# A change to a kernel

A Trainium2 kernel in raw Bass. Each change is traced through the code before it is run; then its result is given, and at the end why.

## The inputs

From the reference program:

~~~python
kernel_name = 'mk_gnn_ffn_d1_gnn_r8_321a0a'
~~~

The reference program's inputs, by name, type and shape:

~~~text
x: float32 [6250, 512]
src: int32 [106250]
dst: int32 [106250]
L0_gnn_W_self: float32 [512, 512]
L0_gnn_b_self: float32 [512]
L0_gnn_W_neigh: float32 [512, 512]
L0_gnn_gamma: float32 [512]
L0_gnn_beta: float32 [512]
L0_gnn_alpha: float32 []
L0_ffn_gate_weight: float32 [16, 512]
L0_ffn_w1: float32 [16, 256, 512]
L0_ffn_w2: float32 [16, 512, 256]
~~~

## The kernel

This version passes the check below. Parts that the changes do not touch are left out, as marked.

~~~python
import concourse.bass as bass
from concourse import mybir
from contextlib import ExitStack
P = 128
N, D, EXPERTS, FF = 6250, 512, 16, 256
EDGES = 106250
CHUNKS = D // P
TILES = -(-N // P)
TAIL = N - (TILES - 1) * P
HALF = 4
UNROLL = 2 * HALF
ROUNDS = (TILES - 1) // UNROLL
EDGE_TILES = -(-EDGES // P)
EDGE_CHUNKS = -(-EDGE_TILES // P)
# ... lines 15 to 20 left out
CAP = (TILES + 1) * P
DUMMY = EXPERTS * CAP
# ... lines 23 to 27 left out
def ready(i):
    return CREDIT + i + 1
def reuse(i, ring):
    return CREDIT - ring + i + 1
def masks(q, n):
    return HALF * q + n
class Count:
    def __init__(self, eng, sem, start):
        self.eng, self.sem, self.start, self.n = eng, sem, start, 0
    def link(self, ins):
        ins.then_inc(self.sem, 1)
        self.n += 1
        self.eng.wait_ge(self.sem, self.start + self.n)
# ... lines 41 to 46 stand in the diff
    f32, f16, bf16, i32 = mybir.dt.float32, mybir.dt.float16, mybir.dt.bfloat16, mybir.dt.int32
    ALU = mybir.AluOpType
    ACT = mybir.ActivationFunctionType
    X = mybir.AxisListType.X
    ds = bass.ds
    ctx = ExitStack()
    with ctx:
        def sem(name):
            return ctx.enter_context(nc.semaphore(name))
        def sems(name, n):
            return [sem(f"{name}{i}") for i in range(n)]
# ... lines 58 to 61 left out
        resid_d = nc.dram_tensor("resid_d", [TILES * P, D], f32).ap()
        bucket = nc.dram_tensor("bucket", [DUMMY + P, 2 * D], f16).ap()
        w1_parts = nc.dram_tensor("w1_parts", [EXPERTS * P, CHUNKS * 2 * FF], f16).ap()
        agg = sb("agg", [P, TILES, D + 1])
# ... lines 66 to 73 left out
        identh = sb("identh", [P, P], f16)
        identb = sb("identb", [P, P], bf16)
        ones = sb("ones", [P, P])
        before = sb("before", [P, EXPERTS + 1])
# ... lines 78 to 96 left out
        gs = sb("gs", [P, 2, UNROLL])
        gb = sb("gb", [P, 2, UNROLL])
# ... lines 99 to 101 left out
        WORK = 18320
        work = sb("work", [P, WORK])
        place = [0]
        def cut(words, start=None):
            if start is not None:
                place[0] = start
            a = place[0]
            place[0] += words
            assert place[0] <= WORK, place[0]
            return work[:, a:a + words]
# ... lines 112 to 146 left out
        stage = cut(CHUNKS * FF).rearrange("p (c n) -> p c n", c=CHUNKS)
        staged = cut(CHUNKS * FF).bitcast(f16).rearrange("p (c a n) -> p c a n", c=CHUNKS, a=2)
        wst = cut((2 * D + EXPERTS) * CHUNKS)
        ws, wn, gw = (wst[:, a * CHUNKS:b * CHUNKS].rearrange("p (c n) -> p c n", c=CHUNKS)
                      for a, b in ((0, D), (D, 2 * D), (2 * D, 2 * D + EXPERTS)))
        bself = cut(D)
# ... lines 153 to 166 stand in the diff
            return cut(GE).rearrange("p (b e) -> p b e", b=HALF)
        logit, cand, logit2, spot, prod, pickf = small(), small(), small(), small(), small(), small()
        lead = cut(HALF)
        row = cut(4 * HALF).bitcast(i32).rearrange("p (h k b) -> p h k b", h=2, k=2)
        rowf = cut(2 * HALF).rearrange("p (k b) -> p k b", k=2)
        mask = cut(GE // 2).bitcast(bf16).rearrange("p (b e) -> p b e", b=HALF)
        run = cut((HALF + 1) * EXPERTS // 2).bitcast(bf16).rearrange("p (b e) -> p b e", b=HALF + 1)
        w1 = cut(CHUNKS * EXPERTS * FF, 0).bitcast(f16).rearrange("p (e c a n) -> p e c a n", e=EXPERTS, c=CHUNKS, a=2)
        W1E = CHUNKS * FF
        EARLY = D_AT // W1E
# ... lines 177 to 196 left out
        after = old[:, STACKED:STACKED + 4 * 448].bitcast(f32)
# ... lines 198 to 203 left out
        ps = ctx.enter_context(nc.psum_tensor("ps", [P, 8, 512], f32))
        def bank16(b, dt=f16):
            return ps[:, b, :].bitcast(dt)
        s_const, s_zero, s_edge, s_pad = sem("s_const"), sem("s_zero"), sem("s_edge"), sem("s_pad")
        a_x, a_st = sems("a_x", UNROLL), sems("a_st", UNROLL)
# ... lines 209 to 214 left out
        c_g = sems("c_g", BODY)
# ... lines 216 to 218 left out
        d_s, d_r = sems("d_s", 2), sems("d_r", 2)
        d_inv, d_sc, d_t, d_hi, d_lo, d_mm, d_h = [sem(f"d_{n}") for n in ("inv", "sc", "t", "hi", "lo", "mm", "h")]
        d_stat, d_hn, d_gm, d_bt, d_pr, d_lk, d_x1 = [sem(f"d_{n}") for n in ("stat", "hn", "gm", "bt", "pr", "lk", "x1")]
        d_x2, d_x2l, d_t2, d_xt = [sem(f"d_{n}") for n in ("x2", "x2l", "t2", "xt")]
        d_lg, d_mask, d_pos, d_row = [sem(f"d_{n}") for n in ("lg", "mask", "pos", "row")]
        d_sc1, d_sc2 = sems("d_sc1", HALF), sems("d_sc2", HALF)
        e_w1 = sem("e_w1")
        e_cnt, e_n, e_base, e_reach, e_list, e_done, e_fill = [sem(f"e_{n}") for n in
                                                               ("cnt", "n", "base", "reach", "list", "done", "fill")]
        f_x = sems("f_x", RING)
        f_t, f_xt, f_mm, f_hid, f_hot, f_acc, f_end = [sem(f"f_{n}") for n in
                                                      ("t", "xt", "mm", "hid", "hot", "acc", "end")]
        g_w2 = sems("g_w2", 4)
# ... lines 232 to 235 left out
        v_link, r_link, k_link, p_link, q_link = sem("v_link"), sem("r_link"), sem("k_link"), sem("p_link"), sem("q_link")
        def rounds(eng, body):
            with eng.Fori(0, ROUNDS) as it:
                body(it, UNROLL, P)
            body(ROUNDS, 1, TAIL)
        def halves(it, n, rows):
# ... lines 242 to 256 stand in the diff
            with eng.Fori(EXPERTS, 2 * EXPERTS) as it:
                body(it, P, "split")
            with eng.Fori(2 * EXPERTS, TILES - 1) as it:
                body(it, P, None)
            body(TILES - 1, TAIL, None)
            with eng.Fori(TILES, STEP_ROUNDS) as it:
                body(it, 0, None)
        def chunks16(a, rows):
            return a.rearrange("p (a c n) -> p a c n", a=2, c=CHUNKS)[:, :, :, 0:rows]
        block = ctx.enter_context(nc.Block())
        @block.sync
        def _(sp):
            full = (EDGE_CHUNKS - 1) * P * P
            rows_left = (EDGES - full) // P
            rest = EDGES - full - rows_left * P
            for a, t in ((src, srci), (dst, dsti)):
                sp.dma_start(t[:, 0:EDGE_CHUNKS - 1, :],
                             a[0:full].rearrange("(c p e) -> p c e", p=P, e=P)).then_inc(s_edge, 16)
            sp.wait_ge(s_pad, 2)
            for a, t in ((src, srci), (dst, dsti)):
                sp.dma_start(t[0:rows_left, EDGE_CHUNKS - 1, :],
                             a[full:full + rows_left * P].rearrange("(p e) -> p e", e=P)).then_inc(s_edge, 16)
                sp.dma_start(t[rows_left:rows_left + 1, EDGE_CHUNKS - 1, 0:rest],
                             a[full + rows_left * P:EDGES].rearrange("(p e) -> p e", p=1)).then_inc(s_edge, 16)
            def load_x(it, b, rows):
                i = UNROLL * it + b
                sp.wait_ge(a_norm, reuse(i, UNROLL))
                sp.dma_start(xin[0:rows, b, :], x[ds(i * P, rows), :]).then_inc(a_x[b], 16)
            def store_table(it, b, rows):
                i = UNROLL * it + b
                sp.wait_ge(a_lo, ready(i))
# ... lines 288 to 307 left out
            for b in range(UNROLL):
                sp.wait_ge(a_st[b], 16 * (1 + ROUNDS + (b == 0)))
            def side(it, rows, w1_turn):
# ... lines 311 to 326 left out
                sp.dma_start(resid_d[ds(i * P, rows), :], cr[0:rows, :]).then_inc(c_rs, 16)
# ... lines 328 to 336 left out
            sp.wait_ge(v_st, 16 * (EXPERTS + 1))
            sp.wait_ge(d_inv, 1)
# ... lines 339 to 365 stand in the diff
                sp.wait_ge(d_sc1[b], 16 * (1 + LAST + (b == 0)))
                sp.wait_ge(d_sc2[b], 16 * (1 + LAST + (b == 0)))
            load_w1(EARLY, EXPERTS)
            sp.wait_ge(e_n, 1)
            zeros = zero[:, :].bitcast(f16)
            for e in range(EXPERTS):
                at = sp.value_load(fillrow[0:1, e:e + 1], min_val=e * CAP, max_val=e * CAP + N)
                sp.dma_start(bucket[ds(at, P), :], zeros).then_inc(e_fill, 16)
            sp.wait_ge(e_fill, 16 * EXPERTS)
            sp.wait_ge(e_done, 1)
            with sp.Fori(0, SLOTS // RING) as it:
                for b in range(RING):
                    k = RING * it + b
                    at = sp.value_load(rowk[0:1, ds(k, 1)], min_val=0, max_val=DUMMY)
                    sp.wait_ge(f_t, k + 1)
                    sp.dma_start(xf[:, b, :], bucket[ds(at, P), :]).then_inc(f_x[b], 16)
# ... lines 382 to 384 left out
            def store_out(it, n, rows):
                for b in range(n):
                    i = UNROLL * it + b
                    sp.wait_ge(g_x, ready(i))
                    sp.dma_start(out[ds(i * P, rows), :], agg[0:rows, ds(i, 1), 0:D]).then_inc(g_out, 16)
# ... lines 390 to 392 left out
        def _(pool):
# ... lines 394 to 422 left out
            pool.memset(agg[:, DIRTY:TILES, :], 0.0).then_inc(s_zero, 1)
            for s in (a_lo, d_gm, d_bt, d_x2l):
                pool.sem_inc(s, CREDIT)
            def low(it, n, rows):
                for b in range(n):
                    i = UNROLL * it + b
                    pool.wait_ge(a_norm, ready(i))
                    pool.tensor_tensor(tb[0:rows, b, D:2 * D], xs[0:rows, b % HALF, :], tb[0:rows, b, 0:D],
                                       ALU.subtract).then_inc(a_lo, 1)
            rounds(pool, low)
            for b in range(UNROLL):
                pool.wait_ge(a_st[b], 16 * (1 + ROUNDS + (b == 0)))
            pool.wait_ge(w_lo, 1)
            def gathers(it, rows, w1_turn):
                for s in range(BODY):
# ... lines 438 to 440 left out
                    pool.nop(nofuse=True)
                    pool.indirect_dma_start(
                        out=gathered[s], out_offset=None, in_=table[:, :],
                        in_offset=bass.IndirectOffsetOnAxis(ap=idxb[:, s:s + 1], axis=0)).then_inc(c_g[s], 16)
            with pool.Fori(0, STEP_ROUNDS) as it:
                gathers(it, 0, None)
            share = P // (2 * HALF)
# ... lines 448 to 483 stand in the diff
            for k, pickd in enumerate((first, second)):
                last = pool.tensor_tensor(mixw[:, k, :, :], pickd[:, :, :], wide(k), ALU.mult)
            lq = Count(pool, q_link, 0)
            lq.link(last)
            pool.tensor_tensor(mixw[:, 0, :, :], mixw[:, 0, :, :], mixw[:, 1, :, :], ALU.add).then_inc(g_mixw, 1)
        @block.scalar
        def _(act):
# ... lines 491 to 494 left out
            def norm(it, n, rows):
                for part in halves(it, n, rows):
                    act.wait_ge(a_stat, part.q + 1)
                    for m in range(part.n):
                        b = part.par * HALF + m
                        i = part.tile(m)
                        act.wait_ge(a_x[b], 16 * (it + 1))
                        act.wait_ge(a_lo, reuse(i, HALF))
                        act.activation(xs[0:rows, m, :], xin[0:rows, b, :], ACT.Identity,
                                       bias=gb[0:rows, 0, b:b + 1], scale=gs[0:rows, 0, b:b + 1])
                        act.wait_ge(a_st[b], 16 * (it + 1))
                        act.activation(tb[0:rows, b, 0:D], xin[0:rows, b, :], ACT.Identity,
                                       bias=gb[0:rows, 0, b:b + 1], scale=gs[0:rows, 0, b:b + 1]).then_inc(a_norm, 1)
# ... lines 508 to 515 left out
            def index_copy(q, h):
                act.copy(idxb[:, h * SHALF:(h + 1) * SHALF], idx_all[:, ds(SHALF * q, SHALF)]).then_inc(c_idx, 1)
            def side(it, rows, w1_turn):
                next_indices(it, 0)
                if w1_turn == "split":
# ... lines 521 to 523 left out
                    act.activation(staged[:, :, 0, :], stage[:, :, :], ACT.Copy, scale=wscale[:, 3:4]).then_inc(v_hi, 1)
# ... lines 525 to 531 left out
                act.activation(cxn[0:rows, :], cx[0:rows, :], ACT.Identity, bias=nmr[0:rows, ds(i, 1)],
                               scale=rstd[0:rows, ds(i, 1)]).then_inc(c_xn, 1)
                act.wait_ge(c_t, i + 2)
                act.wait_ge(c_mm, i + 1)
                act.copy(cxt[:, :, :, 0:rows], chunks16(bank16(4), rows)).then_inc(c_xt, 1)
                next_indices(it, 1)
            for b in range(UNROLL):
                act.wait_ge(a_st[b], 16 * (1 + ROUNDS + (b == 0)))
            act.wait_ge(a_norm, ready(TILES - 1))
# ... lines 541 to 543 left out
            act.activation(wsp[:, 0, :, :], ws[:, :, :], ACT.Copy, scale=wscale[:, 0:1])
            act.activation(wnp[:, 0, :, :], wn[:, :, :], ACT.Copy, scale=wscale[:, 1:2])
# ... lines 546 to 617 stand in the diff
            with act.Fori(0, SLOTS // RING) as it:
                for b in range(RING):
# ... lines 620 to 622 left out
                    act.activation(hid[:, b, :], ps[:, 3 + b, 0:FF], ACT.Silu, scale=wscale[:, 7:8]).then_inc(f_hid, 1)
            act.wait_ge(g_tr, 1)
            act.copy(es2[:, 0:2 * EXPERTS], ps[:, 7, 0:2 * EXPERTS]).then_inc(g_trs, 1)
            def mix(it, n, rows):
                for b in range(n):
                    i = UNROLL * it + b
                    act.wait_ge(g_rt, ready(i))
                    act.wait_ge(g_o, reuse(i, 2))
                    act.copy(mixt[:, b % 2, 0:rows], ps[:, 1 + b % 2, 0:rows]).then_inc(g_rts, 1)
            rounds(act, mix)
        @block.tensor
        def _(pe):
# ... lines 635 to 642 left out
            NJ = TILES - 1
            pe.wait_ge(s_const, 2)
            pe.wait_ge(b_cmp, 1)
            for c in range(EDGE_CHUNKS):
                last = pe.matmul(ps[0:NJ, 6, 0:1], passed[:, c, :], ones[:, 0:1], start=c == 0,
                                 stop=c == EDGE_CHUNKS - 1)
            last.then_inc(b_cnt, 1)
            pe.wait_ge(b_later, 1)
            H = STEPS // 2
            for h in range(2):
                last = pe.matmul(ps[:, h, 0:H], ones[0:NJ, :], later[0:NJ, h * H:(h + 1) * H], start=True, stop=True)
            last.then_inc(b_jb, 1)
            for c in range(EDGE_CHUNKS):
                pe.wait_ge(b_hit, c + 1)
                for t, bank in ((srcf, 2), (dstf, 4)):
                    for h in range(2):
                        last = pe.matmul(ps[:, bank + h, 0:H], t[:, c, :], hit[:, c % 2, h * H:(h + 1) * H],
# ... lines 660 to 668 left out
            def split_mm(to, left, right, n):
                last = None
                for c in range(n):
                    for a, w in ((0, 0), (0, 1), (1, 0)):
                        last = pe.matmul(to, left(a, c), right(w, c), start=c == 0 and a == 0 and w == 0,
                                         stop=c == n - 1 and a == 1)
                return last
            def step(it, s):
                k = BODY * it + s
                b, h = s % SHALF, s // SHALF
                r = 2 * (s % 2)
                if b == 0:
                    pe.wait_ge(c_hot, 2 * it + h + 1)
                pe.wait_ge(c_g[s], 16 * (it + 1))
                pe.wait_ge(c_sum, k + 1)
                oh = hot[:, h, b, :]
                pe.matmul(ps[:, r, :], oh, gathered[s][:, 0:D], start=True, stop=False)
                pe.matmul(ps[:, r, :], oh, gathered[s][:, D:2 * D], start=False, stop=True)
                pe.matmul(ps[:, r + 1, 0:1], oh, onesh[:, :], start=True, stop=True).then_inc(c_step, 1)
            def side_turn(i, rows):
                pe.wait_ge(c_xp, 16 * (i + 1))
                pe.wait_ge(c_xt, i + 1)
                for k in range(2 * CHUNKS):
                    last = pe.transpose(bank16(4)[:, k * P:k * P + rows], cxp[0:rows, k * P:(k + 1) * P], identh[0:rows, 0:rows])
                last.then_inc(c_t, 1)
            def side_project(i, rows):
                pe.wait_ge(c_xt, i + 2)
                pe.wait_ge(c_s, i + 1)
                split_mm(ps[0:rows, 5, :], lambda a, c: cxt[:, a, c, 0:rows], lambda w, c: wsp[:, w, c, :],
                         CHUNKS).then_inc(c_mm, 1)
# ... lines 699 to 706 left out
            with pe.Fori(0, EXPERTS) as it:
                body(it, P, "max")
            powers(1, wmax[:, 2:3], 2)
            with pe.Fori(EXPERTS, TILES - 1) as it:
                body(it, P, None)
            body(TILES - 1, TAIL, None)
# ... lines 713 to 721 stand in the diff
                        last = pe.transpose(ps[:, b % 2, c * P:c * P + r], scaled[0:r, b % 2, c * P:(c + 1) * P],
# ... lines 723 to 766 stand in the diff
            pe.matmul(ps[0:1, 7, 0:EXPERTS], ones16[:, 0:1], run[:, 0, :], start=True, stop=True).then_inc(e_cnt, 1)
            pe.wait_ge(e_n, 1)
# ... lines 769 to 775 left out
            def turn(it, b):
# ... lines 777 to 779 left out
                for j in range(2 * CHUNKS):
                    last = pe.transpose(bank16(b)[:, j * P:(j + 1) * P], xf[:, b, j * P:(j + 1) * P], identh[:, :])
                last.then_inc(f_t, 1)
            def hidden(it, b):
# ... lines 784 to 787 left out
                split_mm(ps[:, 3 + b, 0:FF].unsqueeze(1), lambda a, c: xft[:, b, a, c, :], lambda w, c: w1[:, ds(e, 1), c, w, :],
                         CHUNKS).then_inc(f_mm, 1)
# ... lines 790 to 809 left out
            for c in range(FF // P):
                last = pe.transpose(ps[:, 7, c * EXPERTS:(c + 1) * EXPERTS], mean[0:EXPERTS, c * P:(c + 1) * P],
# ... lines 812 to 814 left out
            for e in range(EXPERTS):
                if e % 4 == 0:
                    pe.wait_ge(g_w2[e // 4], 16 * 4)
                for c in range(FF // P):
                    last = pe.matmul(ps[0:EXPERTS, 0, :], diag[:, c, e, :], w2[:, e, c, :],
# ... lines 820 to 843 left out
        def _(dve):
# ... lines 845 to 853 left out
            NJ = TILES - 1
# ... lines 855 to 869 left out
            H = STEPS // 2
# ... lines 871 to 898 left out
            def norm_a(it, n, rows):
                for part in halves(it, n, rows):
# ... lines 901 to 913 left out
                    at = ds(part.q * HALF, part.n)
# ... lines 915 to 949 left out
            for k, (raw, parts) in enumerate(((ws, wsp), (wn, wnp), (gw, gwp))):
                last = dve.scalar_tensor_tensor(parts[:, 1, :, :], raw[:, :, :], wscale[:, k:k + 1], parts[:, 0, :, :],
# ... lines 952 to 969 left out
            def side(it, rows, w1_turn, s):
# ... lines 971 to 974 left out
                if w1_turn == "split" and s == 6:
                    dve.wait_ge(v_hi, it - EXPERTS + 1)
                    dve.scalar_tensor_tensor(staged[:, :, 1, :], stage[:, :, :], wscale[:, 3:4], staged[:, :, 0, :],
                                             ALU.mult, ALU.subtract).then_inc(v_lo, 1)
# ... lines 979 to 1014 left out
            ln = Count(dve, v_link, count)
            ln.link(dve.memset(run[:, 0, :], 0.0))
            ln.link(dve.tensor_scalar(inv[:, :], agg[:, :, D], 1.0, None, ALU.max))
# ... lines 1018 to 1076 stand in the diff
                    ln.link(last)
                    mean_var = mv[:, UNROLL:2 * UNROLL, :]
                    ln.link(dve.tensor_scalar(var[:, :], mean_var[:, :, 1], EPS, None, ALU.add))
                    rstd_chain(ln, UNROLL)
                    dve.tensor_copy(gs[:, par, 0:HALF], guess[:, 0:HALF])
                    ln.link(dve.tensor_scalar(gs[:, par, HALF:UNROLL], guess[:, HALF:UNROLL], SCALE, None, ALU.mult))
# ... lines 1083 to 1098 stand in the diff
                    ln.link(dve.tensor_reduce(best, vals[r, m, :], X, ALU.max))
                    ln.link(dve.tensor_tensor(cand[r, m, :], vals[r, m, :], wide(best), ALU.is_equal))
                    ln.link(dve.tensor_tensor(cand[r, m, :], cand[r, m, :], over(pick), ALU.mult))
                    ln.link(dve.tensor_reduce(lead[r, m], cand[r, m, :], X, ALU.max))
                    ln.link(dve.tensor_tensor(pickd[r, at, :], cand[r, m, :], wide(lead[r, m]), ALU.is_equal))
                    if k == 0:
                        ln.link(dve.scalar_tensor_tensor(logit2[r, m, :], first[r, at, :], -3.0e38, logit[r, m, :],
                                                         ALU.mult, ALU.add))
# ... lines 1107 to 1127 stand in the diff
            E1 = EXPERTS + 1
            dve.wait_ge(e_cnt, 1)
            ln.link(dve.tensor_copy(es[0:EXPERTS, 0:1], ps[0:EXPERTS, 6, 0:1]))
# ... lines 1131 to 1133 left out
            dve.tensor_tensor(top[:, 1, :], top[:, 1, :], top[:, 0, :], ALU.subtract).then_inc(g_ex, 1)
# ... lines 1135 to 1145 left out
            dve.tensor_scalar(two, past[0:1, :], float(EXPERTS), None, ALU.is_gt)
            ln.link(dve.scalar_tensor_tensor(one, iota_row[0:1, 0:SLOTS], float(P), ps[0:1, 1, 0:SLOTS], ALU.mult, ALU.add))
            dve.tensor_scalar(one, one, -float(CAP), None, ALU.add)
            ln.link(dve.tensor_scalar(three, two, -1.0, 1.0, ALU.mult, ALU.add))
            ln.link(dve.tensor_tensor(one, one, three, ALU.mult))
            dve.scalar_tensor_tensor(rowk[0:1, :], two, float(DUMMY), one, ALU.mult, ALU.add)
            for b in range(HALF):
                dve.wait_ge(d_sc1[b], 16 * (1 + LAST + (b == 0)))
                dve.wait_ge(d_sc2[b], 16 * (1 + LAST + (b == 0)))
            dve.tensor_tensor(hote[:, :, :], past.unsqueeze(2).to_broadcast([P, SLOTS, EXPERTS]),
                              iota_row[:, 1:EXPERTS + 1].unsqueeze(1).to_broadcast([P, SLOTS, EXPERTS]),
                              ALU.is_equal).then_inc(e_done, 1)
            dve.wait_ge(g_exd, 1)
            ln.link(dve.tensor_scalar(top[:, 0, :], top[:, 1, :], 1.0, None, ALU.add))
# ... lines 1160 to 1163 left out
            with dve.Fori(0, SLOTS // RING) as it:
                for b in range(RING):
# ... lines 1166 to 1170 left out
                    dve.tensor_copy(xft[:, b, :, :, :], chunks16(bank16(b), P)).then_inc(f_xt, 1)
# ... lines 1172 to 1176 left out
            part = lambda k: stack[:, :, k * EXPERTS:(k + 1) * EXPERTS]
            w = mixw[:, 0, :, :]
            for k, copies in ((0, (2, 4)), (1, (3, 5)), (6, (7,))):
                ln.link(dve.tensor_copy(part(k), w))
                for c in copies:
                    last = dve.tensor_copy(part(c), part(k))
# ... lines 1183 to 1189 left out
            for c in range(FF // P):
                last = dve.tensor_tensor(diag[:, c, :, :], same,
                                         es2[:, c * EXPERTS:(c + 1) * EXPERTS].unsqueeze(2).to_broadcast([P, EXPERTS, EXPERTS]),
                                         ALU.mult)
            last.then_inc(g_diag, 1)
# ... lines 1195 to 1211 left out
            def mix(it, n, rows):
                for b in range(n):
                    i = UNROLL * it + b
                    slot = agg[0:rows, ds(i, 1), 0:D]
# ... lines 1216 to 1239 left out
~~~

## The check

Each version is built for the chip and then run in the instruction-level simulator with its race detector on. The run must end, and the outputs must be finite and agree with the reference within bounds. A version can fail by a data race, a semaphore race, a deadlock, NaN or inf, wrong values, a read of memory that it has not written, or a refusal by the build. The simulator fills memory that was never written with NaN and refuses most reads of bytes that still belong to an earlier tile.

## Change 1, to the kernel above

~~~diff
--- before.py
+++ after.py
@@ -41,6 +41,7 @@
 class Part:
     def __init__(self, q, par, n=HALF, rows=P):
         self.q, self.par, self.n, self.rows = q, par, n, rows
+        self.opens = isinstance(q, int) and q == 0
     def tile(self, b):
         return HALF * self.q + b
 def build(nc, x, src, dst, w_self, b_self, w_neigh, gamma, beta, alpha, gate_t, w1_t, w2_t, out):
@@ -153,14 +154,14 @@
         assert place[0] <= WORK - 3 * KW
         late = wst[:, 0:SHALF * D].bitcast(f16).rearrange("p (b n) -> p b n", b=SHALF)
         gathered = [gath[:, b, :] for b in range(SHALF)] + [late[:, b, :] for b in range(SHALF)]
-        D_AT = WORK - 11130
+        D_AT = WORK - 13180
         scaled = cut(2 * D, D_AT).rearrange("p (b n) -> p b n", b=2)
         aggt = cut(2 * D).bitcast(f16).rearrange("p (b a c n) -> p b a c n", b=2, a=2, c=CHUNKS)
         sbuf = cut(2 * D).rearrange("p (b n) -> p b n", b=2)
         rbuf = cut(2 * D).rearrange("p (b n) -> p b n", b=2)
         below = cut(2 * D).rearrange("p (b n) -> p b n", b=2)
         x2f = cut(2 * D).rearrange("p (b n) -> p b n", b=2)
-        x2 = cut(HALF * D).bitcast(f16).rearrange("p (b n) -> p b n", b=HALF)
+        x2 = cut(UNROLL * D).bitcast(f16).rearrange("p (b n) -> p b n", b=UNROLL)
         x2t = cut(2 * D).bitcast(f16).rearrange("p (b a c n) -> p b a c n", b=2, a=2, c=CHUNKS)
         GE = HALF * EXPERTS
         def small():
@@ -242,15 +243,14 @@
             return [Part(2 * it + h, h, min(HALF, n - h * HALF), rows) for h in range(-(-n // HALF))]
         LAST = 2 * ROUNDS
         def pipeline(eng, step):
-            tail = Part(LAST, 0, 1, TAIL)
-            step(Part(0, 0), None, None)
-            step(Part(1, 1), Part(0, 0), None)
-            with eng.Fori(0, ROUNDS - 1) as it:
-                step(Part(2 * it + 2, 0), Part(2 * it + 1, 1), Part(2 * it, 0))
-                step(Part(2 * it + 3, 1), Part(2 * it + 2, 0), Part(2 * it + 1, 1))
-            step(tail, Part(LAST - 1, 1), Part(LAST - 2, 0))
-            step(None, tail, Part(LAST - 1, 1))
-            step(None, None, tail)
+            full = lambda t: Part(t, t % 2) if 0 <= t < LAST else Part(LAST, 0, 1, TAIL) if t == LAST else None
+            for t in range(4):
+                step(full(t), full(t - 2), full(t - 3))
+            with eng.Fori(2, ROUNDS) as it:
+                step(Part(2 * it, 0), Part(2 * it - 2, 0), Part(2 * it - 3, 1))
+                step(Part(2 * it + 1, 1), Part(2 * it - 1, 1), Part(2 * it - 2, 0))
+            for t in range(LAST, LAST + 4):
+                step(full(t), full(t - 2), full(t - 3))
         def beside(eng, body):
             with eng.Fori(0, EXPERTS) as it:
                 body(it, P, "max")
@@ -339,27 +339,17 @@
             def load_w1(lo, hi):
                 for e in range(lo, hi):
                     sp.dma_start(w1[:, e, :, :, :].rearrange("p c a n -> p (c a n)"), w1_parts[e * P:(e + 1) * P, :]).then_inc(e_w1, 16)
-            def load_d(nxt, cur, prev):
-                if nxt:
-                    for b in range(nxt.n):
-                        i = nxt.tile(b)
+            def load_step(start, middle, end):
+                for b in range(HALF):
+                    if start and b < start.n:
+                        i = start.tile(b)
                         sp.wait_ge(d_h, reuse(i, 2))
-                        sp.dma_start(sbuf[0:nxt.rows, b % 2, :], self_d[ds(i * P, nxt.rows), :]).then_inc(d_s[b % 2], 16)
-                        if cur and b < cur.n:
-                            load_r(cur, b)
-                    if cur is None and prev is None:
-                        load_w1(0, EARLY)
-                elif cur:
-                    load_r(cur, 0)
-            def load_r(part, b):
-                i = part.tile(b)
-                sp.wait_ge(d_x1, reuse(i, 2))
-                sp.dma_start(rbuf[0:part.rows, b % 2, :], resid_d[ds(i * P, part.rows), :]).then_inc(d_r[b % 2], 16)
-            def load_step(nxt, cur, prev):
-                load_d(nxt, cur, prev)
-                if nxt and cur:
-                    for b in range(nxt.n, cur.n):
-                        load_r(cur, b)
+                        sp.dma_start(sbuf[0:start.rows, b % 2, :], self_d[ds(i * P, start.rows), :]).then_inc(d_s[b % 2], 16)
+                    if middle and b < middle.n:
+                        i = middle.tile(b)
+                        sp.wait_ge(d_x1, reuse(i, 2))
+                        sp.dma_start(rbuf[0:middle.rows, b % 2, :], resid_d[ds(i * P, middle.rows), :]).then_inc(d_r[b % 2], 16)
+            load_w1(0, EARLY)
             pipeline(sp, load_step)
             sp.wait_ge(e_cnt, 1)
             for b in range(HALF):
@@ -448,36 +438,36 @@
             for n, done in enumerate(d_sc1 + d_sc2):
                 pool.dma_start(bucket[DUMMY + n * share:DUMMY + (n + 1) * share, :],
                                zero[n * share:(n + 1) * share, :].bitcast(f16)).then_inc(done, 16)
-            def route(nxt, cur, prev):
-                if nxt:
-                    r = slice(0, nxt.rows)
-                    for b in range(nxt.n):
-                        i = nxt.tile(b)
+            def route(start, middle, end):
+                if middle:
+                    for b in range(middle.n):
+                        i, at = middle.tile(b), middle.par * HALF + b
+                        pool.wait_ge(d_x2, ready(i))
+                        pool.tensor_tensor(x2[0:middle.rows, at, D:2 * D], x2f[0:middle.rows, b % 2, :],
+                                           x2[0:middle.rows, at, 0:D], ALU.subtract).then_inc(d_x2l, 1)
+                if start:
+                    r = slice(0, start.rows)
+                    for b in range(start.n):
+                        i = start.tile(b)
                         slot = agg[r, ds(i, 1), 0:D]
                         pool.wait_ge(d_hn, ready(i))
                         pool.nop(nofuse=True)
                         pool.tensor_tensor(slot, slot, gammab[r, :].unsqueeze(1), ALU.mult).then_inc(d_gm, 1)
-                    for b in range(nxt.n):
-                        i = nxt.tile(b)
+                    for b in range(start.n):
+                        i = start.tile(b)
                         slot = agg[r, ds(i, 1), 0:D]
                         pool.wait_ge(d_gm, ready(i))
                         pool.nop(nofuse=True)
                         pool.tensor_tensor(slot, slot, betab[r, :].unsqueeze(1), ALU.add).then_inc(d_bt, 1)
-                if prev:
-                    pool.wait_ge(d_row, prev.q + 1)
+                if end:
+                    pool.wait_ge(d_row, end.q + 1)
                     pool.nop(nofuse=True)
-                    for b in range(prev.n):
+                    for b in range(end.n):
                         for k, done in ((0, d_sc1), (1, d_sc2)):
                             pool.indirect_dma_start(
-                                out=bucket[:, :], in_=x2[0:prev.rows, b, :], in_offset=None,
-                                out_offset=bass.IndirectOffsetOnAxis(ap=row[0:prev.rows, prev.par, k, b:b + 1], axis=0),
+                                out=bucket[:, :], in_=x2[0:end.rows, end.par * HALF + b, :], in_offset=None,
+                                out_offset=bass.IndirectOffsetOnAxis(ap=row[0:end.rows, end.par, k, b:b + 1], axis=0),
                             ).then_inc(done[b], 16)
-                if cur:
-                    for b in range(cur.n):
-                        i = cur.tile(b)
-                        pool.wait_ge(d_x2, ready(i))
-                        pool.tensor_tensor(x2[0:cur.rows, b, D:2 * D], x2f[0:cur.rows, b % 2, :],
-                                           x2[0:cur.rows, b, 0:D], ALU.subtract).then_inc(d_x2l, 1)
             pipeline(pool, route)
             pool.wait_ge(g_soft, 1)
             wide = lambda k: top[:, k, :].unsqueeze(2).to_broadcast([P, TILES, EXPERTS])
@@ -546,72 +536,66 @@
             act.activation(gwp[:, 0, :, :], gw[:, :, :], ACT.Copy, scale=wscale[:, 2:3]).then_inc(w_hi, 1)
             beside(act, side)
             act.wait_ge(d_inv, 1)
-            def dense(nxt, cur, prev):
+            def dense(start, middle, end):
                 def scale(b):
-                    i, r = nxt.tile(b), slice(0, nxt.rows)
+                    i, r = start.tile(b), slice(0, start.rows)
                     act.wait_ge(d_t, reuse(i, 2))
                     act.nop(nofuse=True)
                     act.activation(scaled[r, b % 2, :].unsqueeze(1), agg[r, ds(i, 1), 0:D], ACT.Copy,
                                    scale=inv[r, ds(i, 1)]).then_inc(d_sc, 1)
                 def high(b):
-                    i = nxt.tile(b)
+                    i = start.tile(b)
                     act.wait_ge(d_t, ready(i))
                     act.wait_ge(d_mm, reuse(i, 2))
-                    act.copy(aggt[:, b % 2, 0, :, 0:nxt.rows],
-                             ps[:, b % 2, :].rearrange("p (c n) -> p c n", c=CHUNKS)[:, :, 0:nxt.rows]).then_inc(d_hi, 1)
+                    act.copy(aggt[:, b % 2, 0, :, 0:start.rows],
+                             ps[:, b % 2, :].rearrange("p (c n) -> p c n", c=CHUNKS)[:, :, 0:start.rows]).then_inc(d_hi, 1)
                 def leaky(b):
-                    i, r = cur.tile(b), slice(0, cur.rows)
-                    slot = agg[r, ds(i, 1), 0:D]
+                    i, r = middle.tile(b), slice(0, middle.rows)
                     act.wait_ge(d_bt, ready(i))
                     act.wait_ge(d_x1, reuse(i, 2))
                     act.nop(nofuse=True)
-                    act.activation(below[r, b % 2, :].unsqueeze(1), slot, ACT.Relu, scale=-1.0).then_inc(d_pr, 1)
-                if nxt:
+                    act.activation(below[r, b % 2, :].unsqueeze(1), agg[r, ds(i, 1), 0:D], ACT.Relu, scale=-1.0).then_inc(d_pr, 1)
+                def move_x2(b):
+                    i = end.tile(b)
+                    act.wait_ge(d_t2, ready(i))
+                    act.wait_ge(d_lg, reuse(i, 2))
+                    act.copy(x2t[:, b % 2, :, :, 0:end.rows], chunks16(bank16(4 + b % 2), end.rows)).then_inc(d_xt, 1)
+                def norm(b):
+                    i, r, c = start.tile(b), slice(0, start.rows), b
+                    slot = agg[r, ds(i, 1), 0:D]
+                    act.activation(slot, slot, ACT.Identity, bias=gb[r, start.par, c:c + 1],
+                                   scale=gs[r, start.par, c:c + 1]).then_inc(d_hn, 1)
+                def norm2(b):
+                    i, r, c, at = middle.tile(b), slice(0, middle.rows), HALF + b, middle.par * HALF + b
+                    act.wait_ge(d_x2l, reuse(i, 2))
+                    act.wait_ge(d_lg, reuse(i, UNROLL))
+                    if not middle.opens:
+                        act.wait_ge(d_sc1[b], 16 * middle.q)
+                        act.wait_ge(d_sc2[b], 16 * middle.q)
+                    act.nop(nofuse=True)
+                    how = dict(bias=gb[r, middle.par, c:c + 1], scale=gs[r, middle.par, c:c + 1])
+                    slot = agg[r, ds(i, 1), 0:D]
+                    act.activation(x2f[r, b % 2, :].unsqueeze(1), slot, ACT.Identity, **how)
+                    act.activation(x2[r, at, 0:D].unsqueeze(1), slot, ACT.Identity, **how).then_inc(d_x2, 1)
+                if start:
                     scale(0)
-                    for b in range(nxt.n):
-                        if b + 1 < nxt.n:
-                            scale(b + 1)
+                for b in range(HALF):
+                    if start and b + 1 < start.n:
+                        scale(b + 1)
+                    if start and b < start.n:
                         high(b)
-                        if cur and b < cur.n:
-                            leaky(b)
-                if cur:
-                    for b in range(nxt.n if nxt else 0, cur.n):
+                    if middle and b < middle.n:
                         leaky(b)
-                if nxt:
-                    act.wait_ge(d_stat, nxt.q + 1)
+                    if end and b < end.n:
+                        move_x2(b)
+                if start or middle:
+                    act.wait_ge(d_stat, (start.q if start else middle.q + 2) + 1)
                     act.nop(nofuse=True)
-                    for b in range(nxt.n):
-                        i, r, c = nxt.tile(b), slice(0, nxt.rows), b
-                        slot = agg[r, ds(i, 1), 0:D]
-                        act.activation(slot, slot, ACT.Identity, bias=gb[r, nxt.par, c:c + 1],
-                                       scale=gs[r, nxt.par, c:c + 1]).then_inc(d_hn, 1)
-                if cur:
-                    if not nxt:
-                        act.wait_ge(d_stat, cur.q + 2)
-                        act.nop(nofuse=True)
-                    r = slice(0, cur.rows)
-                    def norm2(b):
-                        i, c = cur.tile(b), HALF + b
-                        act.wait_ge(d_x2l, reuse(i, 2))
-                        act.wait_ge(d_sc1[b], 16 * (cur.q + 1))
-                        act.wait_ge(d_sc2[b], 16 * (cur.q + 1))
-                        act.nop(nofuse=True)
-                        slot = agg[r, ds(i, 1), 0:D]
-                        act.activation(x2f[r, b % 2, :].unsqueeze(1), slot, ACT.Identity,
-                                       bias=gb[r, 1 - cur.par, c:c + 1], scale=gs[r, 1 - cur.par, c:c + 1])
-                        act.activation(x2[r, b, 0:D].unsqueeze(1), slot, ACT.Identity,
-                                       bias=gb[r, 1 - cur.par, c:c + 1], scale=gs[r, 1 - cur.par, c:c + 1]).then_inc(d_x2, 1)
-                    def move_x2(b):
-                        i = cur.tile(b)
-                        act.wait_ge(d_t2, ready(i))
-                        act.wait_ge(d_lg, reuse(i, 2))
-                        act.copy(x2t[:, b % 2, :, :, 0:cur.rows], chunks16(bank16(4 + b % 2), cur.rows)).then_inc(d_xt, 1)
-                    for b in range(cur.n):
+                for b in range(HALF):
+                    if start and b < start.n:
+                        norm(b)
+                    if middle and b < middle.n:
                         norm2(b)
-                        if b > 1:
-                            move_x2(b - 2)
-                    for b in range(max(cur.n - 2, 0), cur.n):
-                        move_x2(b)
             pipeline(act, dense)
             act.wait_ge(g_ex, 1)
             act.activation(top[:, 1, :], top[:, 1, :], ACT.Exp, scale=wscale[:, 6:7]).then_inc(g_exd, 1)
@@ -713,9 +697,9 @@
             with pe.Fori(TILES, STEP_ROUNDS) as it:
                 body(it, 0, None)
             pe.wait_ge(d_inv, 1)
-            def dense(nxt, cur, prev):
+            def dense(start, middle, end):
                 def turn_agg(b):
-                    i, r = nxt.tile(b), nxt.rows
+                    i, r = start.tile(b), start.rows
                     pe.wait_ge(d_sc, ready(i))
                     pe.wait_ge(d_lo, reuse(i, 2))
                     for c in range(CHUNKS):
@@ -723,44 +707,45 @@
                                             ident[0:r, 0:r])
                     last.then_inc(d_t, 1)
                 def project(b):
-                    i, r = nxt.tile(b), nxt.rows
+                    i, r = start.tile(b), start.rows
                     pe.wait_ge(d_lo, ready(i))
                     pe.wait_ge(d_h, reuse(i, 2))
                     split_mm(ps[0:r, 2 + b % 2, :], lambda a, c: aggt[:, b % 2, a, c, 0:r], lambda w, c: wnp[:, w, c, :],
                              CHUNKS).then_inc(d_mm, 1)
                 def turn_x2(b):
-                    i, r = cur.tile(b), cur.rows
+                    i, r = end.tile(b), end.rows
                     pe.wait_ge(d_x2l, ready(i))
                     pe.wait_ge(d_xt, reuse(i, 2))
                     for k in range(2 * CHUNKS):
-                        last = pe.transpose(bank16(4 + b % 2)[:, k * P:k * P + r], x2[0:r, b, k * P:(k + 1) * P],
-                                            identh[0:r, 0:r])
+                        last = pe.transpose(bank16(4 + b % 2)[:, k * P:k * P + r],
+                                            x2[0:r, end.par * HALF + b, k * P:(k + 1) * P], identh[0:r, 0:r])
                     last.then_inc(d_t2, 1)
                 def gate(b):
-                    i, r = cur.tile(b), cur.rows
+                    i, r = end.tile(b), end.rows
                     pe.wait_ge(d_xt, ready(i))
-                    at = (cur.par * HALF + b) * EXPERTS
+                    at = (end.par * HALF + b) * EXPERTS
                     split_mm(ps[0:r, 6, at:at + EXPERTS], lambda a, c: x2t[:, b % 2, a, c, 0:r],
                              lambda w, c: gwp[:, w, c, :], CHUNKS).then_inc(d_lg, 1)
-                if nxt:
+                if start:
                     turn_agg(0)
-                    for b in range(nxt.n):
-                        if b + 1 < nxt.n:
-                            turn_agg(b + 1)
+                if end:
+                    turn_x2(0)
+                for b in range(HALF):
+                    if start and b + 1 < start.n:
+                        turn_agg(b + 1)
+                    if end and b + 1 < end.n:
+                        turn_x2(b + 1)
+                    if start and b < start.n:
                         project(b)
-                if prev:
-                    pe.wait_ge(d_mask, masks(prev.q, prev.n))
-                    n, r = prev.n, prev.rows
+                    if end and b < end.n:
+                        gate(b)
+                if end:
+                    pe.wait_ge(d_mask, masks(end.q, end.n))
+                    n, r = end.n, end.rows
                     pe.matmul(ps[0:r, 7, 0:n * EXPERTS], before16[0:r, 0:r], mask[0:r, 0:n, :].rearrange("p b e -> p (b e)"),
                               start=True, stop=False)
                     pe.matmul(ps[0:r, 7, 0:n * EXPERTS], ones16[:, 0:r], run[:, 0:n, :].rearrange("p b e -> p (b e)"),
                               start=False, stop=True).then_inc(d_pos, 1)
-                if cur:
-                    turn_x2(0)
-                    for b in range(cur.n):
-                        if b + 1 < cur.n:
-                            turn_x2(b + 1)
-                        gate(b)
             pipeline(pe, dense)
             pe.wait_ge(d_row, LAST + 1)
             pe.matmul(ps[0:EXPERTS, 6, 0:1], run[:, 0, :], ones16[:, 0:1], start=True, stop=True)
@@ -1018,59 +1003,59 @@
             dve.reciprocal(inv[:, :], inv[:, :]).then_inc(d_inv, 1)
             count += ln.n
             CHAIN_LINKS, ROUTE_LINKS = 15, 17
-            def dense(nxt, cur, prev):
+            def dense(start, middle, end):
                 def low(b):
-                    i, r = nxt.tile(b), nxt.rows
+                    i, r = start.tile(b), start.rows
                     dve.wait_ge(d_hi, ready(i))
                     dve.tensor_tensor(aggt[:, b % 2, 1, :, 0:r],
                                       ps[:, b % 2, :].rearrange("p (c n) -> p c n", c=CHUNKS)[:, :, 0:r],
                                       aggt[:, b % 2, 0, :, 0:r], ALU.subtract).then_inc(d_lo, 1)
                 def add_self(b):
-                    i, r = nxt.tile(b), slice(0, nxt.rows)
+                    i, r = start.tile(b), slice(0, start.rows)
                     dve.wait_ge(d_mm, ready(i))
-                    dve.wait_ge(d_s[b % 2], 16 * (2 * nxt.q + b // 2 + 1))
+                    dve.wait_ge(d_s[b % 2], 16 * (2 * start.q + b // 2 + 1))
                     dve.scalar_tensor_tensor(agg[r, ds(i, 1), 0:D], ps[r, 2 + b % 2, :].unsqueeze(1), wscale[r, 5:6],
                                              sbuf[r, b % 2, :].unsqueeze(1), ALU.mult, ALU.add).then_inc(d_h, 1)
                 def stats_h(b):
-                    i, r = nxt.tile(b), slice(0, nxt.rows)
+                    i, r = start.tile(b), slice(0, start.rows)
                     dve.wait_ge(d_h, ready(i))
                     dve.nop(nofuse=True)
                     return dve.bn_stats(stats[r, b, :], agg[r, ds(i, 1), 0:D])
                 def add_residual(b):
-                    i, r = cur.tile(b), slice(0, cur.rows)
+                    i, r = middle.tile(b), slice(0, middle.rows)
                     slot = agg[r, ds(i, 1), 0:D]
                     dve.wait_ge(d_pr, ready(i))
-                    dve.wait_ge(d_r[b % 2], 16 * (2 * cur.q + b // 2 + 1))
+                    dve.wait_ge(d_r[b % 2], 16 * (2 * middle.q + b // 2 + 1))
                     part = rbuf[r, b % 2, :]
                     dve.scalar_tensor_tensor(part, below[r, b % 2, :], minus_alpha[r, :], part, ALU.mult, ALU.add).then_inc(d_lk, 1)
                     dve.wait_ge(d_lk, ready(i))
                     dve.scalar_tensor_tensor(slot, slot, 0.0, part.unsqueeze(1), ALU.max, ALU.add).then_inc(d_x1, 1)
                 def stats_x1(b):
-                    i, r = cur.tile(b), slice(0, cur.rows)
+                    i, r = middle.tile(b), slice(0, middle.rows)
                     dve.wait_ge(d_x1, ready(i))
                     dve.nop(nofuse=True)
                     return dve.bn_stats(stats[r, HALF + b, :], agg[r, ds(i, 1), 0:D])
                 for b in range(HALF):
-                    if nxt and b < nxt.n:
+                    if start and b < start.n:
                         low(b)
-                    if cur and b < cur.n:
+                    if middle and b < middle.n:
                         add_residual(b)
-                    if nxt and 0 < b <= nxt.n - 1:
+                    if start and 0 < b <= start.n - 1:
                         add_self(b - 1)
-                    if cur and b < cur.n:
+                    if middle and b < middle.n:
                         last = stats_x1(b)
-                    if nxt and 0 < b <= nxt.n - 1:
+                    if start and 0 < b <= start.n - 1:
                         last = stats_h(b - 1)
-                if nxt:
-                    add_self(nxt.n - 1)
-                    last = stats_h(nxt.n - 1)
-                if nxt or cur:
-                    turn_no = nxt.q if nxt else cur.q + 1
-                    par = nxt.par if nxt else 1 - cur.par
+                if start:
+                    add_self(start.n - 1)
+                    last = stats_h(start.n - 1)
+                if start or middle:
+                    turn_no = start.q if start else middle.q + 2
+                    par = (start or middle).par
                     ln = Count(dve, k_link, turn_no * CHAIN_LINKS)
                     ln.link(last)
                     dve.nop(nofuse=True)
-                    for on, at in ((nxt, 0), (cur, HALF)):
+                    for on, at in ((start, 0), (middle, HALF)):
                         if on:
                             for b in range(on.n):
                                 last = dve.bn_aggr(mv[0:on.rows, UNROLL + at + b, :], stats[0:on.rows, at + b, :])
@@ -1083,16 +1068,16 @@
                     dve.scalar_tensor_tensor(gb[:, par, :], mean_var[:, :, 0], -1.0, gs[:, par, :], ALU.mult,
                                              ALU.mult).then_inc(d_stat, 1)
                     assert ln.n == CHAIN_LINKS, ln.n
-                if not prev:
+                if not end:
                     return
-                n, rows = prev.n, prev.rows
+                n, rows = end.n, end.rows
                 r, m = slice(0, rows), slice(0, n)
-                ln = Count(dve, r_link, prev.q * ROUTE_LINKS)
-                dve.wait_ge(d_lg, ready(prev.tile(n - 1)))
-                at = ds(prev.q * HALF, n)
+                ln = Count(dve, r_link, end.q * ROUTE_LINKS)
+                dve.wait_ge(d_lg, ready(end.tile(n - 1)))
+                at = ds(end.q * HALF, n)
                 wide = lambda a: a.unsqueeze(2).to_broadcast([rows, n, EXPERTS])
                 over = lambda a: a[r, :].unsqueeze(1).to_broadcast([rows, n, EXPERTS])
-                col = prev.par * HALF * EXPERTS
+                col = end.par * HALF * EXPERTS
                 ln.link(dve.tensor_copy(logit[r, m, :], ps[r, 6, col:col + n * EXPERTS].rearrange("p (b e) -> p b e", b=n)))
                 for k, (vals, pickd) in enumerate(((logit, first), (logit2, second))):
                     best = top[r, k, at]
@@ -1107,21 +1092,22 @@
                 counted = dve.tensor_tensor(mask[r, m, :], first[r, at, :], second[r, at, :], ALU.add)
                 for b in range(n - 1):
                     counted.then_inc(d_mask, 1)
-                    dve.wait_ge(d_mask, masks(prev.q, b + 1))
+                    dve.wait_ge(d_mask, masks(end.q, b + 1))
                     counted = dve.tensor_tensor(run[r, b + 1, :], run[r, b, :], mask[r, b, :], ALU.add)
                 counted.then_inc(d_mask, 1)
-                dve.wait_ge(d_mask, masks(prev.q, n))
-                dve.wait_ge(d_pos, prev.q + 1)
+                dve.wait_ge(d_mask, masks(end.q, n))
+                dve.wait_ge(d_pos, end.q + 1)
                 dve.tensor_tensor(spot[r, m, :], ps[r, 7, 0:n * EXPERTS].rearrange("p (b e) -> p b e", b=n),
                                   over(ecap), ALU.add)
                 ln.link(dve.tensor_tensor(run[r, 0, :], run[r, n - 1, :], mask[r, n - 1, :], ALU.add))
                 for k, pickd in enumerate((first, second)):
                     ln.link(dve.tensor_tensor(prod[r, m, :], pickd[r, at, :], spot[r, m, :], ALU.mult))
                     ln.link(dve.tensor_reduce(rowf[r, k, m], prod[r, m, :], X, ALU.add))
-                for b in range(HALF):
-                    dve.wait_ge(d_sc1[b], 16 * (prev.q + 1))
-                    dve.wait_ge(d_sc2[b], 16 * (prev.q + 1))
-                dve.tensor_copy(row[r, prev.par, :, m], rowf[r, :, m]).then_inc(d_row, 1)
+                if not end.opens:
+                    for b in range(HALF):
+                        dve.wait_ge(d_sc1[b], 16 * end.q)
+                        dve.wait_ge(d_sc2[b], 16 * end.q)
+                dve.tensor_copy(row[r, end.par, :, m], rowf[r, :, m]).then_inc(d_row, 1)
                 assert ln.n == ROUTE_LINKS, ln.n
             pipeline(dve, dense)
             ln = Count(dve, v_link, count)
~~~

### Trace

1. The hunks, in the diff's order.
   - `Part` gains `opens`.
   - `D_AT` moves down 2050 words and `x2` grows from HALF to UNROLL tiles.
   - `pipeline` becomes start = t, middle = t-2, end = t-3.
   - sync: `load_step` is rewritten (`sbuf`, `rbuf`, `d_s`, `d_r`) and early w1 is loaded before the loop.
   - pool: `x2` low halves come first, then gamma/beta, then the scatters on `d_sc1/d_sc2`.
   - scalar: `move_x2` goes to end, and `norm2` takes new `d_lg`, `d_sc` waits and a parity slot.
   - tensor: `turn_x2` and `gate` go to end and interleave with start (banks 0-7).
   - vector: `turn_no` and `par` change, and the row write waits `16 * end.q`, skipped for `opens`.

2. Pipeline indices. TILES = 49, TAIL = 106, ROUNDS = 6, LAST = 12. Trips are (0,-,-), (1,-,-), (2,0,-), (3,1,0). The `Fori(2, ROUNDS)` gives (4,2,1), (5,3,2) up to (11,9,8). Then come (tail,10,9), (-,11,10), (-,tail,11), (-,-,tail). Every part occurs once in each role. In the loop the smallest q of any middle or end is 1, so `opens` false for an expression is right. No part is lost.

3. Space. From D_AT = 5140: six buffers of 1024 give 6144, `x2` 4096 gives 10240, `x2t` gives 11264, six smalls of 64 give 11648, then lead 4, row 16, rowf 8, mask 32 and run 40 give 11748. That is below 13180, and in bytes 46992 of 52720; `cut` asserts the limit. The new start leaves EARLY = 5140 // 1024 = 5 experts, ending at word 5120, below `scaled`. The late w1 loads end at 16384, and `logit` starts at 16404. `scaled` and `aggt` now lie where early w1 used to go, and both old and new writers come after `d_inv`. Closed.

4. Are the statistics paired properly? Start t and middle t-2 share parity; `par = (start or middle).par` matches `gs[r, middle.par, c:c + 1]`. `turn_no` runs 0..12, then 11+2 = 13 and 12+2 = 14; the scalar waits are one more than these. `gs[par]` is rewritten two steps on, after the vector engine has waited on `d_hi` or `d_pr` from the later step, which the scalar engine issues behind its older norms; the Trainium skill's PSUM page calls that queue strict FIFO. k_link stays 15 per step. Closed.

5. Can the engines block each other in a full step? Scalar does scale(0), scale(1), high(0), leaky(0), move_x2(0). PE has done turn_agg(0), turn_x2(0), turn_agg(1), turn_x2(1), so `d_t2` is met. project(0) waits `d_lo`, given by low(0) after high(0); gate(0) waits `d_xt`. turn_x2(2) needs move_x2(0), already passed. Sync at b=2 waits d_h of tile 0; vector issues add_self(0) at b=1 after add_residual(1), whose load sync issued at b=1. `norm2(2)` needs `d_x2l` of tile 0, and pool now serves middle first. `norm2` waits on scatters issued in the preceding pool step. No cycle.

6. Reuse of `x2`. Part q writes slot `par*HALF+b`, last used by q-2. `d_lg` reuse by UNROLL covers PE's transposes (tail: tile 40). `d_sc >= 16 * middle.q` counts the dummy fill plus parts 0..q-2, which is q DMAs. For q = 2 that is the fill and parts 0 and 1?

7. Correction to step 6: parts 0..q-2 are q-1 DMAs, plus the fill makes q; for q = 2 that is the fill and part 0. The count is right. For q = 0 nothing used the slot. `x2f`, `below` and `rbuf` keep two-slot waits by tile.

8. PSUM. Bank 6 is read by vector before it raises `d_mask`, and PE waits `d_mask` before ending the step, so the next gates follow. Bank 7 is rewritten only after the next part's `d_mask`, behind the previous `spot` read. Banks 4 and 5 are guarded by `d_xt`. Nothing open.

9. Are two scatters ever in flight on one `d_sc1[b]` while a partial wait is pending? Previously the row write waited `16 * (prev.q + 1)`, which finished every earlier scatter. Now it waits `16 * end.q`, leaving one earlier scatter possibly unfinished. In full steps another line helps: pool's step t waits `d_x2` for all four middle tiles before its scatters, and each `norm2(b)` waited `16 * (t-2)`, so scatter t-4 is complete before scatter t-3 is issued. Step 4: norm2 with q = 2 waits 32 (fill and part 0); then scatter 1 is issued. Serial on each b.

10. The same at the tail. Step 13: middle 11 has n = 4, norm2 waits 176 for b = 0..3, and pool issues scatter 10. When scatter 10 lands, each semaphore is at 192. Step 14: middle is the tail with n = 1, so only `norm2(0)` runs and waits `d_sc1[0]`, `d_sc2[0]` >= 192. Vector's row write for end 11 waits 176 on all b, met by scatter 9. It raises `d_row` to 12, and pool issues scatter 11 for b = 0..3. For b = 1, 2, 3 no printed wait requires scatter 10 to be complete first.

11. Step 15: vector handles end = tail, `opens` false, and the loop `for b in range(HALF)` waits `16 * 12` = 192 on every b. For b = 1..3, scatter 10 (176 to 192) and scatter 11 (192 to 208) may both be outstanding, so increments of 11 can fill in for missing ones of 10. Does queue order save it? The Trainium skill's DMA page says a DMA counts its engines separately and that two DMAs in flight sharing a semaphore let such a wait pass early; sharing a queue does not order completion. `d_row` carries no completion of scatter 10. The ambiguity stands.

12. Does the early pass corrupt data? The tail writes only `row[r, 0, :, 0:1]`, column b = 0, whose scatter 10 was confirmed by scalar in step 14. Scatters on b = 1..3 read other columns. So no memory race follows, and the later 16 * 13 waits are full totals.

13. Weighing: indices, space, banks, statistics and progress close. The one fault is the wait of 192 on `d_sc1[1..3]` and `d_sc2[1..3]` in the last step, which increments of two unordered scatters can meet. A race detector for semaphores should report it although values would survive. The remaining doubt is whether it treats the two scatters on pool's queue as ordered. The forecast is a semaphore race.

Verdict before the run: it fails with a semaphore race (chance of passing: 30 in 100).

### Result

The version failed with a semaphore race.

~~~text
SemaphoreRace: DVE (I-9591) waits for semaphore $199 d_sc11 >= 192, which can be met by Pool (I-1852) (incremented it to 192) and also by Pool (I-1880) (incremented it to 208): on hardware the wait may pass after either.
~~~

## Trying a fix

Steps 10 and 11 found it. `d_sc11` is `d_sc1[1]`; DVE's 192 is `16 * end.q` for the tail. Pool's increments to 192 and 208 are scatters 10 and 11. Pool must see scatter 10 complete on every `b` before issuing scatter 11; `norm2` gives that only for full parts.

~~~diff
--- before.py
+++ after.py
@@ -462,4 +462,7 @@
                 if end:
                     pool.wait_ge(d_row, end.q + 1)
+                    for b in range(HALF):
+                        pool.wait_ge(d_sc1[b], 16 * (end.q + 1))
+                        pool.wait_ge(d_sc2[b], 16 * (end.q + 1))
                     pool.nop(nofuse=True)
                     for b in range(end.n):
~~~

Before scatter q, the fill and scatters 0 to q-1 make q+1 full DMAs, so each new wait is reachable and exact. Scatter 11 then follows the counted 192, and DVE's wait is unambiguous. In full steps `norm2` already required this. Every wait names earlier Pool work, so no cycle arises, and all four tail counts are 208. The remaining risk is a second fault in the new pipeline that the first one hid. Chance of passing: 82 in 100.

The patched version passed the check.

The pass confirms that exact waits on Pool before each scatter remove the ambiguity in the simulator; the patched version was not run on a chip. The patch cures the fault. It gives up the overlap of scatter 11 with 10 for b = 1..3, and of the tail's scatter with 11. "Pool must see" is too strong: the tail writes only column 0, so DVE's row wait could have covered `range(end.n)` instead, a form no run tested.

## Why change 1 failed

The rule: an increment that a wait does not count is safe when it is ordered after the wait, or after the increments that the wait counted. Here it was ordered after neither. The Trainium skill's DMA page states the same hazard for two DMAs in flight on one semaphore.

The old kernel waited `16 * (prev.q + 1)` on every b before `d_row`, so every earlier scatter had landed before Pool issued the next.

By the code, only the checker objects: the tail writes `row` column 0, whose scatters on b = 0 are confirmed, and later waits ask for full totals. Not run on a chip.

The trace in hindsight. The forecast was right. Steps 9 to 11 decided it, and they hold: `norm2` keeps the scatters serial in full steps, and the tail drops that for b = 1..3.

Step 6 ended on a question naming "parts 0 and 1" for q = 2; step 7 put it right as the fill and part 0.

The result settles step 13's doubt: the checker does not treat Pool's two scatters as ordered by their queue. The patched version supports this, since it keeps the vector engine's wait and adds only completion waits on Pool. Step 12's finding that no data is harmed follows from the code, not from a run. The step 3 space total covers only printed cuts.

To carry over. When a wait on a shared DMA semaphore is loosened by one transfer, find the line that orders the newer transfer after the wait itself, or after the completion of the older transfer that the wait counts. Check that line too on a short last part, which may skip some slots while the waiting loop still covers all.
